# A change to a kernel

A Trainium2 kernel in raw Bass. Each change is traced through the code before it is run; then its result is given, and at the end why.

## The inputs

From the reference program:

~~~python
kernel_name = 'mk_xattn_ffn_d2_seqx_r8_7f602e'
~~~

The reference program's inputs, by name, type and shape:

~~~text
x: float32 [1, 1024, 128]
ctx_1024: float32 [1, 6404, 128]
mask_Bx1x1xS2_fk0: float32 [1, 1, 1, 6404]
L0_xattn_Wq: float32 [128, 128]
L0_xattn_bq: float32 [128]
L0_xattn_Wk: float32 [128, 128]
L0_xattn_bk: float32 [128]
L0_xattn_Wv: float32 [128, 128]
L0_xattn_bv: float32 [128]
L0_xattn_Wo: float32 [128, 128]
L0_xattn_bo: float32 [128]
L0_ffn_ws1: float32 [128, 128]
L0_ffn_bs1: float32 [128]
L0_ffn_ws2: float32 [128, 128]
L0_ffn_bs2: float32 [128]
L0_ffn_We1: float32 [31, 128, 128]
L0_ffn_Be1: float32 [31, 128]
L0_ffn_We2: float32 [31, 128, 128]
L0_ffn_Be2: float32 [31, 128]
L0_ffn_Wr: float32 [128, 31]
L0_ffn_br: float32 [31]
L1_xattn_w_sim: float32 [384]
L1_xattn_b_sim: float32 [1]
L1_xattn_W_qv: float32 [512, 128]
L1_xattn_b_qv: float32 [128]
L1_ffn_gate_w: float32 [128, 32]
L1_ffn_shared_gate_w: float32 [128, 256]
L1_ffn_shared_up_w: float32 [128, 256]
L1_ffn_shared_down_w: float32 [256, 128]
L1_ffn_routed_gate_w: float32 [32, 128, 256]
L1_ffn_routed_up_w: float32 [32, 128, 256]
L1_ffn_routed_down_w: float32 [32, 256, 128]
~~~

## The kernel

This version passes the check below. Parts that the changes do not touch are left out, as marked.

~~~python
from contextlib import ExitStack
import numpy as np
import concourse.bass as bass
from concourse import mybir
F32 = mybir.dt.float32
BF16 = mybir.dt.bfloat16
ALU = mybir.AluOpType
ACT = mybir.ActivationFunctionType
AX = mybir.AxisListType
P = 128
BANK = 512
TOKENS = 1024
DIM = 128
TT = TOKENS // P
KEYS = 6404
KT = -(-KEYS // P)
KEY_TAIL = KEYS - (KT - 1) * P
KPAD = KT * P
STEP_TILES = BANK // P
STEPS = -(-KT // STEP_TILES)
LAST_TILES = KT - (STEPS - 1) * STEP_TILES
HEADS = 16
DH = DIM // HEADS
GH = 4
GROUPS = HEADS // GH
STRIP = P // GH
SCALE = float(1.0 / np.sqrt(np.float32(DH)))
# ... lines 28 to 33 left out
HALF = TOKENS // 2
HT = HALF // P
UNITS = STEP_TILES * GH
LAST_UNITS = LAST_TILES * GH
PASS_UNITS = (STEPS - 1) * UNITS + LAST_UNITS
PROBS = 8
PV_LAG = 4
# ... lines 41 to 46 stand in the diff
    with engine.Fori(0, (STEPS - 3) // 2) as i:
        step(2 * i + 1, 1, STEP_TILES, i)
        step(2 * i + 2, 0, STEP_TILES, i + 1)
# ... lines 50 to 55 left out
def over_passes(engine, run):
    with engine.Fori(0, GROUPS - 1) as g:
# ... lines 58 to 63 left out
def build_program(nc, x, ctx_in, mask, wq, bq, wk, bk, wv, bv, wo, bo, ws1, bs1, ws2, bs2, we1, be1, we2, be2,
                  wr, br, w_sim, b_sim, w_qv, b_qv, gate_w, sh_gate, sh_up, sh_down, rt_gate, rt_up, rt_down, out):
    ctx = ExitStack()
    with ctx:
        def sb(name, shape, dt=F32):
            return ctx.enter_context(nc.sbuf_tensor(name, shape, dt))
        def sem(name):
            return ctx.enter_context(nc.semaphore(name))
        def dram(name, shape, dt):
            return nc.dram_tensor(name, shape, dt, kind="Internal").ap()
        experts0 = we1.shape[0]
        items0 = experts0 + 1
# ... lines 76 to 84 stand in the diff
        xn = sb("xn", [P, TT, DIM])
        xnT = sb("xnT", [P, TOKENS])
        turned = sb("turned", [P, TOKENS])
        c_nat = sb("c_nat", [P, KT, DIM])
        c_T = sb("c_T", [P, KPAD])
        v_nat = sb("v_nat", [P, KT, DIM])
        k_parts = sb("k_parts", [P, 3 * KPAD], BF16)
        sims = k_parts[:, 0:2 * KEYS].bitcast(F32)
        ke = [sb(f"ke{i}", [P, GH, BANK], BF16) for i in range(2)]
        km = [sb(f"km{i}", [P, GH, BANK], BF16) for i in range(2)]
        qe = [sb(f"qe{i}", [P, GH, HALF], BF16) for i in range(2)]
        qm = [sb(f"qm{i}", [P, GH, HALF], BF16) for i in range(2)]
        vs = [sb(f"vs{i}", [P, STEP_TILES, GH, STRIP]) for i in range(2)]
        probs = sb("probs", [P, PROBS, BANK])
# ... lines 99 to 101 left out
        zeros = sb("zeros", [P, BANK], BF16)
# ... lines 103 to 129 left out
        gates = sb("gates", [P, TT, 32])
        gatesT = acc_sb[0:32, :]
        gcol = sb("gcol", [P, 4, TT])
# ... lines 133 to 136 left out
        row_max = sb("row_max", [P, TT])
        ew = sb("ew", [P, P])
        w1s = ke[0][:, :, :].rearrange("p a b -> p (a b)").bitcast(F32)[:, 0:4 * P].rearrange("p (s n) -> p s n", s=4)
# ... lines 140 to 148 stand in the diff
        var_ready std_ready xn_ready turn_ready turn_copied
        ctxT_ready ctxT_copied k_ready k_read v_ready v_copied q_ready
        negmin_ready maskparts_ready kparts_ready qparts_ready mr_stored kst_mask qst_stored res_ready
        max_ready max_free negc_ready ct_ready cparts_ready run_maxed shift_chain den_ready at_ready o_ready
        weighed vs_free ke_free score_ready exp_done acc_copied vs_ready step_maxed
        qm_loaded qe_loaded crows_loaded ones_ready
        attn_ready x1_ready rl_ready lg_ready e_ready gates_ready gt_ready gt_copied b2_ready
# ... lines 156 to 162 stand in the diff
        kst_piece = [sem(f"kst_piece{i}") for i in range(len(PIECES))]
        kst_mask = sem("kst_mask_rows")
        kst_rest = sem("kst_rest")
        qe_loaded = [sem(f"qe_loaded{i}") for i in range(2)]
        qm_loaded = [sem(f"qm_loaded{i}") for i in range(2)]
        crows_loaded = [sem(f"crows_loaded{i}") for i in range(2)]
# ... lines 169 to 175 stand in the diff
        def col(v):
            return v.rearrange("(p a) -> p a", a=1)
        @block.sync
        def _(sp):
            sp.dma_start(x_nat[:, :, :], x[0].rearrange("(t p) d -> p t d", p=P)).then_inc(S["x_loaded"], 16)
            c_full = ctx_in[0, 0:(KT - 1) * P, :].rearrange("(t p) d -> p t d", p=P)
            for i in range(3):
                a, b = 16 * i, min(16 * i + 16, KT - 1)
                sp.dma_start(c_nat[:, a:b, :], c_full[:, a:b, :]).then_inc(ctx_loaded[i], 16)
            sp.dma_start(c_nat[:, 48:KT - 1, :], c_full[:, 48:KT - 1, :]).then_inc(ctx_loaded[3], 16)
            sp.wait_ge(S["tail_zeroed"], 1)
            sp.dma_start(c_nat[0:KEY_TAIL, KT - 1, :], ctx_in[0, (KT - 1) * P:KEYS, :]).then_inc(ctx_loaded[3], 16)
            loads = [(w_q[:, :], wq), (w_k[:, :], wk), (w_v[:, :], wv), (w_o[:, :], wo),
                     (cols[:, 0:1], col(bq)), (cols[:, 1:2], col(bk)), (bv_row[:, :], row(bv)), (bo_row[:, :], row(bo))]
            for dst, src in loads:
                sp.dma_start(dst, src).then_inc(S["w_loaded"], 16)
# ... lines 192 to 202 left out
            for dst, src in late:
                sp.dma_start(dst, src).then_inc(S["ffn_w_loaded"], 16)
# ... lines 205 to 208 left out
            for k in range(2):
                sp.dma_start(q_stack[:, ROW_MASK + 3 * k:ROW_MASK + 3 * k + 3, :],
                             const_rows[0:3 * HEADS, k * TOKENS:(k + 1) * TOKENS]).then_inc(S["qst_stored"], 16)
# ... lines 212 to 217 left out
            def store_keys(g, a, b, done):
                lo, hi = a * BANK, min(b * BANK, KPAD)
                for r, (part, _) in enumerate(PAIRS):
                    sp.dma_start(k_stack[g * GH:(g + 1) * GH, r * DH:(r + 1) * DH, lo:hi],
                                 k_parts[g * GH * DH:(g + 1) * GH * DH, part * KPAD + lo:part * KPAD + hi]).then_inc(done, 16)
# ... lines 223 to 236 left out
            def load_keys(dst, sems, g, s, slot, tiles):
# ... lines 238 to 257 left out
            def load_pass(g, half, more):
                N = 2 * g + half
                def step(s, slot, tiles, nth):
# ... lines 261 to 263 left out
                    sp.sem_inc(S["ke_free"], 1)
# ... lines 265 to 275 left out
                    load_qe(ng, nhalf)
                over_steps(sp, step)
# ... lines 278 to 283 stand in the diff
                for dst, src in sources:
                    sp.dma_start(dst, src).then_inc(wit_loaded[slot], 16)
            def routed(e, slot):
                load_item(e, slot, [
                    (w1s[:, slot, :], we1[bass.ds(e, 1), :, :].rearrange("a p n -> p (a n)")),
                    (w2s[:, slot, :], we2[bass.ds(e, 1), :, :].rearrange("a p n -> p (a n)")),
                    (b1s[:, slot:slot + 1], be1[bass.ds(e, 1), :].rearrange("a p -> p a"))])
            with sp.Fori(0, items0 // 4 - 1) as i:
                for k in range(4):
                    routed(4 * i + k, k)
# ... lines 294 to 314 stand in the diff
        def _(pool):
            pool.memset(ident[:, :], 0.0).then_inc(S["ident_done"], 1)
            pool.memset(c_nat[:, KT - 1, :], 0.0).then_inc(S["tail_zeroed"], 1)
            pool.memset(maskp[:, :], 3.0).then_inc(S["mask_padded"], 1)
            pool.wait_ge(S["ident_done"], 1)
            pool.affine_select(out=ident[:, :], in_=ident[:, :], compare_op=ALU.not_equal, fill=1.0, base=0,
                               pattern=[[-1, P]], channel_multiplier=1).then_inc(S["ident_done"], 1)
            pool.wait_ge(S["negmin_ready"], 1)
            pool.partition_all_reduce(small[:, 1:2], small[:, 0:1], P, bass.bass_isa.ReduceOp.max)\
# ... lines 324 to 327 left out
            pool.memset(zeros[:, :], 0.0)
            pool.memset(vs[0][:, :, :, :], 0.0)
            pool.memset(vs[1][:, :, :, :], 0.0).then_inc(S["slots_zeroed"], 1)
# ... lines 331 to 341 left out
            def stage(g, half, more):
                def step(s, slot, tiles, nth):
                    pool.wait_ge(S["weighed"], PASS_UNITS * (2 * g + half) + UNITS * before(s) + PROBS)
                    pool.sem_inc(S["vs_free"], 1)
                    src = v_nat[:, bass.ds(STEP_TILES * s, tiles), bass.ds(GH * DH * g, GH * DH)]
                    pool.tensor_copy(vs[slot][:, 0:tiles, :, 0:DH], src.rearrange("p t (h d) -> p t h d", d=DH))\
# ... lines 348 to 351 left out
            with pool.Fori(0, items0 // 4) as i:
                for k in range(4):
# ... lines 354 to 359 stand in the diff
                pool.tensor_copy(ew[:, :], turned[:, bass.ds(q * P, P)]).then_inc(S["ew_staged"], 1)
            with pool.Fori(0, TT) as q:
                stage_ew(q)
            pool.wait_ge(S["mrow_ready"], 1)
            pool.partition_all_reduce(small[:, 9:10], small[:, 8:9], P, bass.bass_isa.ReduceOp.max)\
                .then_inc(S["gmax_ready"], 1)
# ... lines 366 to 377 stand in the diff
            last.then_inc(S["turn_ready"], 1)
        @block.tensor
        def _(pe):
            pe.wait_ge(S["ident_done"], 2)
            def turn_ctx(s):
# ... lines 383 to 386 left out
                for k in range(key_tiles_of(s)):
                    last = pe.transpose(ps[:, s % 2, k * P:(k + 1) * P], c_nat[:, 4 * s + k, :], ident[:, :])
# ... lines 389 to 405 left out
            pe.wait_ge(S["turn_copied"], 2)
# ... lines 407 to 418 left out
            pe.sem_inc(S["weighed"], PROBS)
            pe.sem_inc(S["max_ready"], 1)
            def scores(U, u, slot, first, queries):
                t, h = u // GH, u % GH
                pe.wait_ge(S["exp_done"], U + u + (2 if slot == 0 and not first and u < 2 else 1))
# ... lines 424 to 438 left out
            def turn_shift(n):
                pe.wait_ge(S["negc_ready"], n + 1)
                pe.transpose(ps[0:GH * HT, 3, 0:P], neg_max[:, :], ident[:, :]).then_inc(S["ct_ready"], 1)
# ... lines 442 to 454 left out
            def run_pass(g, half, more):
# ... lines 456 to 468 left out
                def step(s, slot, tiles, nth):
                    units, U = tiles * GH, PASS_UNITS * N + UNITS * s
                    first, last = (isinstance(s, int) and s == k for k in (0, STEPS - 1))
# ... lines 472 to 506 left out
            pe.wait_ge(S["turn_copied"], 4)
# ... lines 508 to 513 left out
            pe.wait_ge(S["turn_copied"], 6)
# ... lines 515 to 529 left out
            pe.sem_inc(S["y_ready"], 8)
# ... lines 531 to 541 left out
            def item_weights(slot, turn_):
                pe.wait_ge(wit_loaded[slot], 48 * (turn_ + 1))
# ... lines 544 to 563 left out
            pe.wait_ge(S["turn_copied"], 8)
# ... lines 565 to 590 left out
            pe.sem_inc(S["sim_ready"], 1)
            pe.sem_inc(S["pt_ready"], 2)
            pe.sem_inc(S["hq_read"], 2)
# ... lines 594 to 615 left out
            pe.wait_ge(S["turn_copied"], 10)
            pe.wait_ge(S["wf_ready"], 2)
            for t in range(TT):
                cut = slice(t * P, (t + 1) * P)
                dst = ps[:, t // 4, (t % 4) * P:(t % 4 + 1) * P]
                pe.matmul(dst, xnT[:, cut], w_feat[:, 0, :], start=True, stop=False)
                pe.matmul(dst, turned[:, cut], w_feat[:, 1, :], start=False, stop=False)
                last = pe.matmul(dst, acc_sb[:, cut], w_feat[:, 2, :], start=False, stop=True)
            last.then_inc(S["f_ready"], 1)
            pe.wait_ge(S["xn_ready"], 4)
            turn(pe, xn, 6)
            pe.wait_ge(S["turn_copied"], 12)
            for t in range(TT):
# ... lines 629 to 675 stand in the diff
            def copy_turned(dst, bank):
                turns[0] += 1
                act.wait_ge(S["turn_ready"], turns[0])
                for half in range(2):
                    act.copy(dst[:, half * BANK:(half + 1) * BANK], ps[:, bank + half, :]).then_inc(S["turn_copied"], 1)
# ... lines 681 to 686 left out
            copy_turned(xnT, 6)
            for s in range(STEPS + 1):
                if s < STEPS:
                    w = key_tiles_of(s) * P
                    act.wait_ge(S["ctxT_ready"], s + 1)
                    act.copy(c_T[:, s * BANK:s * BANK + w], ps[:, s % 2, 0:w]).then_inc(S["ctxT_copied"], 1)
                if s:
# ... lines 694 to 702 left out
                    act.copy(v_nat[:, 4 * (s - 1):4 * (s - 1) + w // P, :],
                             ps[:, 4 + (s - 1) % 2, 0:w].rearrange("p (t n) -> p t n", n=DIM)).then_inc(S["v_copied"], 1)
            act.sem_inc(S["exp_done"], 3)
            act.wait_ge(S["qst_stored"], 16 * (len(PAIRS) + 2))
            def exp_pass(g, half, more):
                def step(s, slot, tiles, nth):
                    U = PASS_UNITS * (2 * g + half) + UNITS * s
                    first = isinstance(s, int) and s == 0
                    for u in range(tiles * GH):
                        act.wait_ge(S["score_ready"], U + u + 1)
                        act.wait_ge(S["weighed"], U + u + (1 + PROBS // 2 if first and u < PROBS // 2 else 1))
# ... lines 714 to 725 left out
            act.copy(gatesT[:, :], ps[0:32, 5:7, :].rearrange("p b n -> p (b n)")).then_inc(S["gt_copied"], 1)
            act.sem_inc(S["h_done"], 2)
# ... lines 728 to 741 left out
            def copy_sims(q, c):
                w = width(c)
                act.wait_ge(S["sim_ready"], STEPS * q + c + 2)
                act.copy(sims[:, c * BANK:c * BANK + w], ps[:, c % 2, 0:w]).then_inc(S["sim_copied"], 1)
            act.sem_inc(S["sim_copied"], 2)
# ... lines 747 to 758 left out
            with act.Fori(0, TT - 1) as q:
# ... lines 760 to 764 left out
            copy_turned(turned, 6)
            deviations()
            copy_turned(xnT, 6)
# ... lines 768 to 783 stand in the diff
            def link(ins):
                links[0] += 1
                ins.then_inc(S["chain"], 1)
                dve.wait_ge(S["chain"], links[0])
            norms = [0]
            def layernorm(src):
                norms[0] += 1
                for t in range(TT):
                    last = dve.bn_stats(stats[:, t, :], src[:, t, :])
                link(last)
                for t in range(TT):
                    last = dve.bn_aggr(mean_var[:, t, :], stats[:, t, :])
                link(last)
# ... lines 797 to 811 left out
            dve.memset(const_rows[:, TOKENS:2 * TOKENS], 0.0).then_inc(S["crow_done"], 1)
# ... lines 813 to 824 left out
            for half in range(2):
                dve.wait_ge(S["q_ready"], half + 1)
                cut = slice(half * BANK, (half + 1) * BANK)
# ... lines 828 to 833 left out
            for s in range(STEPS):
# ... lines 835 to 837 left out
                split(probs[:, s % 2, 0:w], probs[:, 5, 0:w], *parts).then_inc(S["kparts_ready"], 1)
                dve.wait_ge(S["kparts_ready"], s + 1)
            dve.sem_inc(S["max_free"], 2)
            dve.sem_inc(S["run_maxed"], 1)
            dve.sem_inc(S["o_ready"], 1)
            dve.sem_inc(S["acc_copied"], 1)
            def max_pass(n):
# ... lines 845 to 860 left out
                dve.tensor_scalar(neg_max[:, :], run_max[:, :], -1.0, None, ALU.mult).then_inc(S["negc_ready"], 1)
                dve.wait_ge(S["ct_ready"], n + 1)
                src = ps[0:GH * HT, 3, 0:P]
                hi, mid, lo = (shift_parts[:, a, :] for a in range(3))
                dve.tensor_copy(hi, src).then_inc(S["shift_chain"], 1)
                dve.wait_ge(S["shift_chain"], 3 * n + 1)
                dve.tensor_tensor(shift_f[:, :], src, hi, ALU.subtract).then_inc(S["shift_chain"], 1)
# ... lines 868 to 871 left out
            def normalise(g, half, n):
                dve.wait_ge(S["weighed"], PASS_UNITS * (n + 1) + PROBS)
                dve.tensor_copy(acc_sb[:, 0:HALF], ps[:, 7, :]).then_inc(S["acc_copied"], 1)
# ... lines 875 to 878 left out
                dve.tensor_tensor(xn[:, half * HT:(half + 1) * HT, bass.ds(GH * DH * g, GH * DH)]
                                  .rearrange("p t (h d) -> p t h d", d=DH), sums[:, :, :, 0:DH],
                                  rden[:, :, :].rearrange("p t (h a) -> p t h a", a=1).to_broadcast([P, HT, GH, DH]),
                                  ALU.mult).then_inc(S["o_ready"], 1)
# ... lines 883 to 907 left out
            dve.tensor_reduce(small[:, 24:32], lg[:, :, 0:E], AX.X, ALU.max, negate=True).then_inc(S["lg_ready"], 1)
# ... lines 909 to 919 left out
            dve.tensor_tensor(gates[:, :, 0:E], lg[:, :, 0:E], lg2[:, :, 0:E], ALU.subtract).then_inc(S["gates_ready"], 1)
            dve.wait_ge(S["b2_ready"], 1)
            link(dve.tensor_tensor(res[:, :, :], banks2(2), x_nat[:, :, :], ALU.add))
            dve.tensor_tensor(res[:, :, :], res[:, :, :], xn[:, :, :], ALU.add).then_inc(S["res1_ready"], 1)
            dve.wait_ge(S["res1_ready"], 1)
            dve.sem_inc(S["y_read"], 10)
            def add_items(i):
                for k in range(4):
                    dve.wait_ge(S["gcol_ready"], 4 * i + k + 1)
                    for half in range(2):
# ... lines 930 to 932 left out
                        for t in range(4):
                            tt = 4 * half + t
# ... lines 935 to 944 left out
            dve.wait_ge(S["turn_copied"], 8)
# ... lines 946 to 948 left out
            dve.sem_inc(S["pt_copied"], 2)
            dve.sem_inc(S["hq_ready"], 1)
# ... lines 951 to 957 left out
            def row_maximum(q):
                dve.wait_ge(S["cmax_ready"], STEPS * q + STEPS)
                dve.tensor_reduce(nmax1[:, 0:1], chunk_max[:, :], AX.X, ALU.max, negate=True).then_inc(S["nmax_ready"], 1)
                dve.wait_ge(S["nmax_ready"], q + 1)
                dve.tensor_copy(row_max[:, bass.ds(q, 1)], nmax1[:, 0:1]).then_inc(S["rmax_stored"], 1)
# ... lines 963 to 965 left out
            def co_tile(q, more):
# ... lines 967 to 979 left out
                dve.tensor_reduce(small[:, 4:5], dens[:, :], AX.X, ALU.add).then_inc(S["co_chain"], 1)
# ... lines 981 to 986 left out
                dve.tensor_scalar(res[:, bass.ds(q, 1), :].rearrange("p a n -> p (a n)"), ps[:, 4, 0:P], small[:, 5:6],
                                  None, ALU.mult).then_inc(S["hq_ready"], 1)
# ... lines 989 to 994 left out
            link(dve.tensor_tensor(row_max[:, :], rc, row_max[:, :], ALU.subtract))
            link(dve.tensor_scalar(row_max[:, :], row_max[:, :], bsim_row[:, 0:1], None, ALU.add))
            dve.tensor_reduce(small[:, 8:9], row_max[:, :], AX.X, ALU.max).then_inc(S["mrow_ready"], 1)
            dve.wait_ge(S["gmax_ready"], 1)
            dve.tensor_scalar(small[:, 12:13], small[:, 9:10], -1.0, None, ALU.mult).then_inc(S["gneg_ready"], 1)
            dve.wait_ge(S["bsum_ready"], 1)
            link(dve.reciprocal(small[:, 13:14], small[:, 11:12]))
            dve.tensor_scalar(small[:, 16:24], small[:, 16:24], small[:, 13:14], None, ALU.mult).then_inc(S["batt_ready"], 1)
            dve.wait_ge(S["hc_ready"], 1)
            link(dve.tensor_copy(small[:, 14:15], ps[:, 5, 64:65]))
            dve.scalar_tensor_tensor(out=w_feat[:, 0, :], in0=w_feat[:, 3, :], scalar=small[:, 14:15], in1=w_feat[:, 0, :],
                                     op0=ALU.mult, op1=ALU.add).then_inc(S["wf_ready"], 1)
            dve.wait_ge(S["turn_copied"], 10)
# ... lines 1008 to 1013 stand in the diff
            for j in range(7):
                dve.memset(lg[:, :, E1 + j:E1 + j + 1], -1e30 * (j + 1))
                dve.memset(sel8[:, :, 1 + j:2 + j], -1e30 * (j + 1))
            link(dve.tensor_copy(lg[:, :, 0:E1], ps[:, 4, 0:TT * 32].rearrange("p (t e) -> p t e", e=32)))
            for t in range(TT):
                last = dve.max(top8[:, t, :], lg[:, t, 0:E1])
            link(last)
            dve.tensor_copy(sel8[:, :, 0:1], top8[:, :, 0:1]).then_inc(S["top1_ready"], 1)
            dve.wait_ge(S["top1_ready"], 1)
            for t in range(TT):
# ... lines 1024 to 1060 stand in the diff
        'L1_xattn_W_qv', 'L1_xattn_b_qv', 'L1_ffn_gate_w', 'L1_ffn_shared_gate_w', 'L1_ffn_shared_up_w',
        'L1_ffn_shared_down_w', 'L1_ffn_routed_gate_w', 'L1_ffn_routed_up_w', 'L1_ffn_routed_down_w']
_OUTS = [((1, 1024, 128), 'float32')]
# ... lines 1064 to 1080 left out
~~~

## The check

Each version is built for the chip and then run in the instruction-level simulator with its race detector on. The run must end, and the outputs must be finite and agree with the reference within bounds. A version can fail by a data race, a semaphore race, a deadlock, NaN or inf, wrong values, a read of memory that it has not written, or a refusal by the build. The simulator fills memory that was never written with NaN and refuses most reads of bytes that still belong to an earlier tile.

## Change 1, to the kernel above

~~~diff
--- before.py
+++ after.py
@@ -41,6 +41,7 @@
 SCORE_BANKS = 3
 PAIRS_STEP = GH * HT // 2
 PASS_PAIRS = STEPS * PAIRS_STEP
+RING = 8
 PIECES = [(0, 4), (4, 8), (8, 12), (12, 13)]
 def over_steps(engine, step):
     step(0, 0, STEP_TILES, 0)
@@ -76,9 +77,12 @@
         inter1 = sh_gate.shape[1]
         blocks1 = inter1 // P
         experts1 = rt_gate.shape[0]
+        tiles1 = -(-((TOKENS - experts1) // P + experts1) // RING) * RING
         k_stack = dram("k_stack", [HEADS, ROWS, KPAD], BF16)
         q_stack = dram("q_stack", [HEADS, ROWS, TOKENS], BF16)
         mask_rows = dram("mask_rows", [6, KPAD], BF16)
+        xs_sorted = dram("xs_sorted", [tiles1 * P, DIM], F32)
+        y_sorted = dram("y_sorted", [tiles1 * P, DIM], F32)
         ident = sb("ident", [P, P])
         x_nat = sb("x_nat", [P, TT, DIM])
         res = sb("res", [P, TT, DIM])
@@ -140,9 +144,35 @@
         w2s = ke[1][:, :, :].rearrange("p a b -> p (a b)").bitcast(F32)[:, 0:4 * P].rearrange("p (s n) -> p s n", s=4)
         hid = [probs[:, i, :] for i in range(2)]
         v_flat = v_nat[:, :, :].rearrange("p t n -> p (t n)")
-        wgs = v_flat[:, 0:4 * inter1].rearrange("p (s n) -> p s n", s=4)
-        wus = v_flat[:, 4 * inter1:8 * inter1].rearrange("p (s n) -> p s n", s=4)
-        wds = v_flat[:, 8 * inter1:12 * inter1].rearrange("p (s b n) -> p s b n", s=4, b=blocks1)
+        spare = k_parts[:, 2 * KPAD:3 * KPAD].bitcast(F32)
+        sh_gu = spare[:, 0:2 * inter1]
+        sh_d = spare[:, 2 * inter1:3 * inter1].rearrange("p (b n) -> p b n", b=blocks1)
+        xs_in = spare[:, 3 * inter1:3 * inter1 + RING * DIM].rearrange("p (s n) -> p s n", s=RING)
+        wgu = v_flat[:, 0:RING * 2 * inter1].rearrange("p (s n) -> p s n", s=RING)
+        wd = v_flat[:, RING * 2 * inter1:RING * 3 * inter1].rearrange("p (s b n) -> p s b n", s=RING, b=blocks1)
+        route0, route1 = (v[:, :, :, :].rearrange("p a b n -> p (a b n)") for v in vs)
+        tri = route0[:, 0:P]
+        ones = route0[:, P:2 * P]
+        fill_steps = route0[:, 2 * P:2 * P + TT]
+        tile_ids = route0[0:1, 3 * P:3 * P + tiles1]
+        tile_expert_f = route0[0:1, 3 * P + tiles1:3 * P + 2 * tiles1]
+        below = probs[:, 4:6, :].rearrange("p a n -> p (a n)")[:, 0:experts1 * experts1]\
+            .rearrange("p (e f) -> p e f", e=experts1)
+        pair_f = probs[:, 6:8, :].rearrange("p a n -> p (a n)")[:, 0:experts1 * experts1]\
+            .rearrange("p (e f) -> p e f", e=experts1)
+        tile_f = probs[:, 2:5, :].rearrange("p a n -> p (a n)")[0:1, 0:tiles1 * experts1]\
+            .rearrange("p (j e) -> p j e", j=tiles1)
+        counted = (TT + 1) * experts1
+        count = route1[:, 0:counted].rearrange("p (t e) -> p t e", e=experts1)
+        starts = route1[:, counted:counted + 4 * experts1]\
+            .rearrange("p (a e) -> p a e", e=experts1)
+        tile_expert = sb("tile_expert", [1, tiles1], mybir.dt.int32)
+        slot_f = sb("slot_f", [P, TT])
+        slot_of = sb("slot_of", [P, TT], mybir.dt.uint32)
+        xsT_t = [probs[:, 3, i * P:(i + 1) * P] for i in range(2)]
+        silu_t = [probs[:, 0, i * inter1:(i + 1) * inter1] for i in range(2)]
+        hid_t = [probs[:, 1, i * inter1:(i + 1) * inter1] for i in range(2)]
+        hidT_t = [probs[:, 2, i * inter1:(i + 1) * inter1] for i in range(2)]
         ps = ctx.enter_context(nc.psum_tensor("ps", [P, 8, BANK], F32))
         names = """ident_done tail_zeroed mask_padded minmask_done crow_done slots_zeroed
         x_loaded w_loaded mask_loaded ffn_w_loaded chain
@@ -156,7 +186,9 @@
         h_ready h_done y_ready y_read gcol_ready
         ew_ready ew_staged ew_free sim_ready sim_copied nmax_ready p_ready pt_ready pt_copied hq_ready hq_read
         rc_ready mrow_ready gmax_ready bexp_ready bsum_ready batt_ready hc_ready wf_ready f_ready x3_ready
-        lg1_ready sg_ready xs_ready gates1_ready gu_ready sg_done hd_ready y1_ready y1_read gcol1_ready
+        lg1_ready sg_ready xs_ready gates1_ready gu_ready sg_done hd_ready y1_ready y1_read
+        route_const xs_zeroed rank_ready slots_ready experts_ready scattered y_stored gathered
+        xt_ready xt_copied t_gu_ready t_sg_done t_hd_ready ht_ready ht_copied down_done y_copied sh_loaded
         res1_ready xn_attn out_stored cmax_ready rmax_stored co_chain gneg_ready top1_ready score1_ready""".split()
         S = {n: sem(n) for n in names}
         ctx_loaded = [sem(f"ctx_loaded{i}") for i in range(4)]
@@ -169,7 +201,7 @@
         ke_loaded = [sem(f"ke_loaded{i}") for i in range(2)]
         km_loaded = [sem(f"km_loaded{i}") for i in range(2)]
         wit_loaded = [sem(f"wit_loaded{i}") for i in range(4)]
-        wit1_loaded = [sem(f"wit1_loaded{i}") for i in range(4)]
+        tile_loaded = [sem(f"tile_loaded{i}") for i in range(RING)]
         block = ctx.enter_context(nc.Block())
         def row(v):
             return v.rearrange("(a n) -> a n", a=1).to_broadcast([P, v.shape[0]])
@@ -278,6 +310,9 @@
                 if more:
                     load_shift(ng, nhalf)
             over_passes(sp, load_pass)
+            zero_rows = zeros[:, 0:2 * DIM].bitcast(F32).rearrange("p (a n) -> p a n", a=1)
+            sp.dma_start(xs_sorted.rearrange("(j p) n -> p j n", p=P), zero_rows.to_broadcast([P, tiles1, DIM]))\
+              .then_inc(S["xs_zeroed"], 16)
             sp.wait_ge(S["attn_ready"], 1)
             def load_item(e, slot, sources):
                 sp.wait_ge(S["y_ready"], 2 * e + 2)
@@ -294,21 +329,33 @@
             for k in range(3):
                 routed(items0 - 4 + k, k)
             load_item(items0 - 1, 3, [(w1s[:, 3, :], ws1), (w2s[:, 3, :], ws2), (b1s[:, 3:4], col(bs1))])
+            for dst, src in [(sh_gu[:, 0:inter1], sh_gate), (sh_gu[:, inter1:2 * inter1], sh_up),
+                             (sh_d, sh_down.rearrange("(b p) n -> p b n", p=P))]:
+                sp.dma_start(dst, src).then_inc(S["sh_loaded"], 16)
             sp.wait_ge(S["f_ready"], 1)
-            def load_item1(e, slot, g_src, u_src, d_src):
-                sp.wait_ge(S["y1_ready"], 2 * e + 2)
-                sp.dma_start(wgs[:, slot, :], g_src).then_inc(wit1_loaded[slot], 16)
-                sp.dma_start(wus[:, slot, :], u_src).then_inc(wit1_loaded[slot], 16)
-                sp.dma_start(wds[:, slot, :, :], d_src).then_inc(wit1_loaded[slot], 16)
-            def routed1(e, slot):
-                load_item1(e + 1, slot, rt_gate[bass.ds(e, 1), :, :].rearrange("a p n -> p (a n)"),
-                           rt_up[bass.ds(e, 1), :, :].rearrange("a p n -> p (a n)"),
-                           rt_down[bass.ds(e, 1), :, :].rearrange("a (b p) n -> p (a b) n", p=P))
-            load_item1(0, 0, sh_gate, sh_up, sh_down.rearrange("(b p) n -> p b n", p=P))
-            with sp.Fori(0, experts1 // 4) as i:
-                for k in range(4):
-                    routed1(4 * i + k, (k + 1) % 4)
-            sp.wait_ge(S["y1_read"], 2 * (experts1 + 1) + 10)
+            sp.wait_ge(S["experts_ready"], 1)
+            sp.wait_ge(S["scattered"], 16 * TT)
+            def load_tile(j, slot):
+                e = nc.values_load(tile_expert[0:1, bass.ds(j, 1)], engines=(mybir.EngineType.SP,), min_val=0,
+                                   max_val=experts1 - 1)
+                sp.wait_ge(S["down_done"], j + 1)
+                for dst, src in [(xs_in[:, slot, :], xs_sorted[bass.ds(j * P, P), :]),
+                                 (wgu[:, slot, 0:inter1], rt_gate[bass.ds(e, 1), :, :].rearrange("a p n -> p (a n)")),
+                                 (wgu[:, slot, inter1:2 * inter1], rt_up[bass.ds(e, 1), :, :].rearrange("a p n -> p (a n)")),
+                                 (wd[:, slot, :, :], rt_down[bass.ds(e, 1), :, :].rearrange("a (b p) n -> p (a b) n", p=P))]:
+                    sp.dma_start(dst, src).then_inc(tile_loaded[slot], 16)
+            def store_ring(i):
+                sp.wait_ge(S["y_copied"], RING * i + RING + 2)
+                sp.dma_start(y_sorted[bass.ds(i * (RING * P), RING * P), :].rearrange("(k p) n -> p k n", p=P),
+                             c_nat[:, bass.ds(i * RING, RING), :]).then_inc(S["y_stored"], 16)
+            for k in range(RING):
+                load_tile(k, k)
+            with sp.Fori(0, tiles1 // RING - 1) as i:
+                for k in range(RING):
+                    load_tile(RING * i + RING + k, k)
+                store_ring(i)
+            store_ring(tiles1 // RING - 1)
+            sp.wait_ge(S["y1_read"], 4)
             sp.dma_start(out[0].rearrange("(t p) d -> p t d", p=P), x_nat[:, :, :]).then_inc(S["out_stored"], 16)
             sp.wait_ge(S["out_stored"], 16)
         @block.gpsimd
@@ -354,6 +401,17 @@
                     pool.wait_ge(S["y_read"], 2 * (4 * i + k) + 4)
                     pool.tensor_copy(gcol[:, k, :], gates[:, :, bass.ds(4 * i + k, 1)].rearrange("p t a -> p (t a)"))\
                         .then_inc(S["gcol_ready"], 1)
+            pool.memset(ones[:, :], 1.0)
+            pool.memset(tri[:, :], 1.0).then_inc(S["route_const"], 1)
+            pool.memset(below, 1.0).then_inc(S["route_const"], 1)
+            pool.iota(fill_steps[:, :], pattern=[[P, TT]], base=0, channel_multiplier=0, allow_small_or_imprecise_dtypes=True)
+            pool.iota(tile_ids[:, :], pattern=[[1, tiles1]], base=0, channel_multiplier=0,
+                      allow_small_or_imprecise_dtypes=True).then_inc(S["route_const"], 1)
+            pool.wait_ge(S["route_const"], 3)
+            pool.affine_select(out=tri[:, :], in_=tri[:, :], compare_op=ALU.is_gt, fill=0.0, base=0,
+                               pattern=[[1, P]], channel_multiplier=-1)
+            pool.affine_select(out=below, in_=below, compare_op=ALU.is_gt, fill=0.0, base=0,
+                               pattern=[[1, experts1], [-1, experts1]], channel_multiplier=0).then_inc(S["route_const"], 1)
             pool.wait_ge(S["ew_ready"], 1)
             def stage_ew(q):
                 pool.wait_ge(S["sim_ready"], STEPS * q + 1)
@@ -366,12 +424,17 @@
             pool.wait_ge(S["bexp_ready"], 1)
             pool.partition_all_reduce(small[:, 11:12], small[:, 10:11], P, bass.bass_isa.ReduceOp.add)\
                 .then_inc(S["bsum_ready"], 1)
-            pool.wait_ge(S["gates1_ready"], 1)
-            with pool.Fori(0, experts1 // 4) as i:
-                for k in range(4):
-                    pool.wait_ge(S["y1_read"], 2 * (4 * i + k) + 6)
-                    pool.tensor_copy(gcol[:, (k + 1) % 4, :], gates[:, :, bass.ds(4 * i + k, 1)].rearrange("p t a -> p (t a)"))\
-                        .then_inc(S["gcol1_ready"], 1)
+            pool.wait_ge(S["xs_zeroed"], 16)
+            pool.wait_ge(S["xs_ready"], 1)
+            pool.wait_ge(S["slots_ready"], 1)
+            for t in range(TT):
+                pool.indirect_dma_start(xs_sorted, bass.IndirectOffsetOnAxis(ap=slot_of[:, t:t + 1], axis=0),
+                                        res[:, t, :], None).then_inc(S["scattered"], 16)
+            pool.wait_ge(S["y_stored"], 16 * (tiles1 // RING))
+            for t in range(TT):
+                pool.indirect_dma_start(turned[:, t * P:(t + 1) * P], None, y_sorted,
+                                        bass.IndirectOffsetOnAxis(ap=slot_of[:, t:t + 1], axis=0))\
+                    .then_inc(S["gathered"], 16)
         def turn(pe, src, banks):
             for t in range(TT):
                 last = pe.transpose(ps[:, banks + t // 4, (t % 4) * P:(t % 4 + 1) * P], src[:, t, :], ident[:, :])
@@ -629,47 +692,76 @@
                 last = pe.matmul(ps[:, 4, t * 32:(t + 1) * 32], xnT[:, t * P:(t + 1) * P], w_gate1[:, :],
                                  start=True, stop=True)
             last.then_inc(S["lg1_ready"], 1)
-            pe.wait_ge(S["xs_ready"], 1)
-            turn(pe, res, 6)
-            pe.wait_ge(S["turn_copied"], 14)
-            def gate_up(n, half, blk, slot, tokens):
+            def gate_up(n, half, blk):
                 pe.wait_ge(S["hd_ready"], n + 1)
                 cut = slice(half * HALF, (half + 1) * HALF)
-                pe.matmul(ps[:, 2 * blk, :], wgs[:, slot, blk * P:(blk + 1) * P], tokens[:, cut], start=True, stop=True)
-                pe.matmul(ps[:, 2 * blk + 1, :], wus[:, slot, blk * P:(blk + 1) * P], tokens[:, cut], start=True, stop=True)\
-                  .then_inc(S["gu_ready"], 1)
-            def down(m, half, slot):
-                pe.wait_ge(S["hd_ready"], blocks1 * (m + 1) + 2)
-                pe.wait_ge(S["y1_read"], m + 9)
+                pe.matmul(ps[:, 2 * blk, :], sh_gu[:, blk * P:(blk + 1) * P], xnT[:, cut], start=True, stop=True)
+                pe.matmul(ps[:, 2 * blk + 1, :], sh_gu[:, inter1 + blk * P:inter1 + (blk + 1) * P], xnT[:, cut],
+                          start=True, stop=True).then_inc(S["gu_ready"], 1)
+            def down(half):
+                pe.wait_ge(S["hd_ready"], blocks1 * (half + 1) + 2)
                 for t in range(4):
                     for blk in range(blocks1):
                         last = pe.matmul(ps[:, 4 + half, t * P:(t + 1) * P], probs[:, 4 + 2 * half + blk, t * P:(t + 1) * P],
-                                         wds[:, slot, blk, :], start=(blk == 0), stop=(blk == blocks1 - 1))
+                                         sh_d[:, blk, :], start=(blk == 0), stop=(blk == blocks1 - 1))
                 last.then_inc(S["y1_ready"], 1)
-            def item1(e, slot, turn_, tokens, nxt):
-                for half in range(2):
-                    m = 2 * e + half
-                    if half == 0:
-                        gate_up(blocks1 * (m + 1), 1, 0, slot, tokens)
-                        gate_up(blocks1 * (m + 1) + 1, 1, 1, slot, tokens)
-                    elif nxt is not None:
-                        nslot, nturn = nxt
-                        pe.wait_ge(wit1_loaded[nslot], 48 * (nturn + 1))
-                        gate_up(blocks1 * (m + 1), 0, 0, nslot, turned)
-                        gate_up(blocks1 * (m + 1) + 1, 0, 1, nslot, turned)
-                    down(m, half, slot)
-            pe.sem_inc(S["y1_ready"], 8)
-            pe.wait_ge(wit1_loaded[0], 48)
-            for blk in range(blocks1):
-                gate_up(blk, 0, blk, 0, xnT)
-            item1(0, 0, 0, xnT, (1, 0))
-            with pe.Fori(0, experts1 // 4 - 1) as i:
-                for k in range(4):
-                    item1(4 * i + k + 1, (k + 1) % 4, i, turned, ((k + 2) % 4, i + (1 if k >= 2 else 0)))
-            last_i = experts1 // 4 - 1
-            for k in range(4):
-                item1(4 * last_i + k + 1, (k + 1) % 4, last_i, turned,
-                      ((k + 2) % 4, last_i + (1 if k >= 2 else 0)) if k < 3 else None)
+            pe.wait_ge(S["sh_loaded"], 48)
+            gate_up(0, 0, 0)
+            gate_up(1, 0, 1)
+            pe.wait_ge(S["route_const"], 4)
+            pe.wait_ge(S["gates1_ready"], 1)
+            pe.matmul(ps[:, 6, 0:TT * experts1], tri[:, :], gates[:, :, :].rearrange("p t e -> p (t e)"), start=True, stop=True)
+            pe.matmul(ps[:, 7, 0:TT * experts1], ones[:, :], gates[:, :, :].rearrange("p t e -> p (t e)"), start=True, stop=True)\
+              .then_inc(S["rank_ready"], 1)
+            gate_up(2, 1, 0)
+            gate_up(3, 1, 1)
+            down(0)
+            down(1)
+            def turn_tokens(j, slot, k, turn_):
+                pe.wait_ge(tile_loaded[slot], 64 * (turn_ + 1))
+                pe.wait_ge(S["xt_copied"], j + 1)
+                pe.transpose(ps[:, 6 + k % 2, 0:P], xs_in[:, slot, :], ident[:, :]).then_inc(S["xt_ready"], 1)
+            def tile_gate_up(j, slot, k):
+                pe.wait_ge(S["xt_copied"], j + 3)
+                pe.wait_ge(S["t_hd_ready"], j + 1)
+                pe.matmul(ps[:, k % 2, :], xsT_t[k % 2], wgu[:, slot, :], start=True, stop=True).then_inc(S["t_gu_ready"], 1)
+            def turn_hidden(j, k):
+                pe.wait_ge(S["t_hd_ready"], j + 3)
+                pe.wait_ge(S["ht_copied"], j + 1)
+                for blk in range(blocks1):
+                    last = pe.transpose(ps[:, 2 + k % 2, blk * P:(blk + 1) * P], hid_t[k % 2][:, blk * P:(blk + 1) * P],
+                                        ident[:, :])
+                last.then_inc(S["ht_ready"], 1)
+            def tile_down(j, slot, k):
+                pe.wait_ge(S["ht_copied"], j + 3)
+                pe.wait_ge(S["y_copied"], j + 1)
+                for blk in range(blocks1):
+                    last = pe.matmul(ps[:, 4 + k % 2, 0:P], hidT_t[k % 2][:, blk * P:(blk + 1) * P], wd[:, slot, blk, :],
+                                     start=(blk == 0), stop=(blk == blocks1 - 1))
+                last.then_inc(S["down_done"], 1)
+            def ring(i, first, last):
+                for k in range(RING):
+                    j = RING * i + k
+                    if not (last and k == RING - 1):
+                        tile_gate_up(j + 1, (k + 1) % RING, k + 1)
+                    if not (last and k >= RING - 2):
+                        turn_tokens(j + 2, (k + 2) % RING, k, i + (1 if k >= RING - 2 else 0))
+                    turn_hidden(j, k)
+                    if not (first and k == 0):
+                        tile_down(j - 1, (k - 1) % RING, k + 1)
+            pe.sem_inc(S["down_done"], RING)
+            pe.sem_inc(S["xt_ready"], 2)
+            pe.sem_inc(S["t_gu_ready"], 2)
+            pe.sem_inc(S["ht_ready"], 2)
+            pe.wait_ge(S["y1_read"], 2)
+            turn_tokens(0, 0, 0, 0)
+            turn_tokens(1, 1, 1, 0)
+            tile_gate_up(0, 0, 0)
+            ring(0, True, False)
+            with pe.Fori(1, tiles1 // RING - 1) as i:
+                ring(i, False, False)
+            ring(tiles1 // RING - 1, False, True)
+            tile_down(tiles1 - 1, RING - 1, 1)
         @block.scalar
         def _(act):
             turns = [0]
@@ -768,16 +860,32 @@
             act.wait_ge(S["top1_ready"], 1)
             act.activation(small[:, 48:56], top8[:, :, 0:1].rearrange("p t a -> p (t a)"), ACT.Sigmoid)\
                .then_inc(S["score1_ready"], 1)
-            copy_turned(turned, 6)
             act.sem_inc(S["sg_done"], 2)
-            def silus(n, blk):
+            for n in range(2 * blocks1):
+                blk = n % blocks1
                 act.wait_ge(S["gu_ready"], n + 1)
                 act.wait_ge(S["hd_ready"], n + 1)
                 act.activation(probs[:, blk, :], ps[:, 2 * blk, :], ACT.Silu).then_inc(S["sg_done"], 1)
-            with act.Fori(0, experts1 + 1) as e:
-                for half in range(2):
-                    for blk in range(blocks1):
-                        silus(2 * blocks1 * e + blocks1 * half + blk, blk)
+            act.sem_inc(S["xt_copied"], 2)
+            act.sem_inc(S["t_sg_done"], 2)
+            act.wait_ge(S["y1_read"], 2)
+            def copy_tokens(j, k):
+                act.wait_ge(S["xt_ready"], j + 3)
+                act.wait_ge(S["t_gu_ready"], j + 1)
+                act.copy(xsT_t[k % 2], ps[:, 6 + k % 2, 0:P]).then_inc(S["xt_copied"], 1)
+            def ring_values(i, last):
+                for k in range(RING):
+                    j = RING * i + k
+                    act.wait_ge(S["t_gu_ready"], j + 3)
+                    act.wait_ge(S["t_hd_ready"], j + 1)
+                    act.activation(silu_t[k % 2], ps[:, k % 2, 0:inter1], ACT.Silu).then_inc(S["t_sg_done"], 1)
+                    if not (last and k >= RING - 2):
+                        copy_tokens(j + 2, k)
+            copy_tokens(0, 0)
+            copy_tokens(1, 1)
+            with act.Fori(0, tiles1 // RING - 1) as i:
+                ring_values(i, False)
+            ring_values(tiles1 // RING - 1, True)
         @block.vector
         def _(dve):
             links = [0]
@@ -1008,6 +1116,7 @@
             dve.tensor_tensor(acc_sb[:, :], xnT[:, :], turned[:, :], ALU.mult).then_inc(S["wf_ready"], 1)
             dve.wait_ge(S["f_ready"], 1)
             link(dve.tensor_tensor(x_nat[:, :, :], banks2(0), x_nat[:, :, :], ALU.add))
+            dve.sem_inc(S["hd_ready"], 2)
             layernorm(x_nat)
             dve.wait_ge(S["lg1_ready"], 1)
             E1 = experts1
@@ -1024,37 +1133,77 @@
                 last = dve.match_replace(lg2[:, t, 0:E1 + 7], sel8[:, t, :], lg[:, t, 0:E1 + 7], 3e38)
             link(last)
             dve.tensor_scalar(gates[:, :, 0:E1], lg2[:, :, 0:E1], 3e38, None, ALU.is_equal).then_inc(S["gates1_ready"], 1)
-            dve.memset(gcol[:, 0, :], 1.0)
             dve.wait_ge(S["score1_ready"], 1)
             dve.tensor_tensor(res[:, :, :], xn[:, :, :],
                               small[:, 48:56].rearrange("p (t a) -> p t a", a=1).to_broadcast([P, TT, DIM]), ALU.mult)\
                .then_inc(S["xs_ready"], 1)
-            dve.wait_ge(S["xs_ready"], 1)
-            dve.sem_inc(S["hd_ready"], 2)
-            dve.sem_inc(S["y1_read"], 10)
-            def item1(e, slot):
-                for half in range(2):
-                    for blk in range(blocks1):
-                        n = 2 * blocks1 * e + blocks1 * half + blk
-                        dve.wait_ge(S["sg_done"], n + 3)
-                        dve.wait_ge(S["y1_ready"], 2 * e + half + 7)
-                        dve.tensor_tensor(probs[:, 4 + 2 * half + blk, :], probs[:, blk, :], ps[:, 2 * blk + 1, :], ALU.mult)\
-                           .then_inc(S["hd_ready"], 1)
-                for half in range(2):
-                    m = 2 * e + half
-                    dve.wait_ge(S["y1_ready"], m + 9)
-                    dve.wait_ge(S["y1_read"], m + 9)
-                    for t in range(4):
-                        tt = 4 * half + t
-                        last = dve.scalar_tensor_tensor(out=x_nat[:, tt, :], in0=ps[:, 4 + half, t * P:(t + 1) * P],
-                                                        scalar=gcol[:, slot, tt:tt + 1], in1=x_nat[:, tt, :],
-                                                        op0=ALU.mult, op1=ALU.add)
-                    last.then_inc(S["y1_read"], 1)
-            item1(0, 0)
-            with dve.Fori(0, experts1 // 4) as i:
-                for k in range(4):
-                    dve.wait_ge(S["gcol1_ready"], 4 * i + k + 1)
-                    item1(4 * i + k + 1, (k + 1) % 4)
+            dve.wait_ge(S["rank_ready"], 1)
+            dve.wait_ge(S["route_const"], 4)
+            totals = ps[:, 7, 0:TT * E1].rearrange("p (t e) -> p t e", e=E1)
+            link(dve.memset(count[:, 0, :], 0.0))
+            for t in range(TT):
+                link(dve.tensor_tensor(count[:, t + 1, :], totals[:, t, :], count[:, t, :], ALU.add))
+            fills_of = pair_f[:, 0:TT, :].rearrange("p t e -> p (t e)").rearrange("p (e t) -> p e t", t=TT)
+            link(dve.tensor_tensor(fills_of, count[:, TT, :].rearrange("p (e a) -> p e a", a=1).to_broadcast([P, E1, TT]),
+                                   fill_steps[:, :].rearrange("p (a t) -> p a t", a=1).to_broadcast([P, E1, TT]), ALU.is_gt))
+            link(dve.tensor_reduce(starts[:, 0, :], fills_of, AX.X, ALU.add))
+            link(dve.tensor_tensor(pair_f, starts[:, 0:1, :].to_broadcast([P, E1, E1]), below, ALU.mult))
+            link(dve.tensor_reduce(starts[:, 1, :], pair_f, AX.X, ALU.add))
+            link(dve.tensor_scalar(starts[:, 3, :], starts[:, 1, :], float(P), None, ALU.mult))
+            place = pair_f[:, 0:TT, :]
+            link(dve.tensor_tensor(place, ps[:, 6, 0:TT * E1].rearrange("p (t e) -> p t e", e=E1), count[:, 0:TT, :], ALU.add))
+            link(dve.tensor_tensor(place, place, starts[:, 3:4, :].to_broadcast([P, TT, E1]), ALU.add))
+            link(dve.tensor_tensor(place, place, gates[:, :, :], ALU.mult))
+            link(dve.tensor_reduce(slot_f[:, :], place, AX.X, ALU.add))
+            dve.tensor_copy(slot_of[:, :], slot_f[:, :]).then_inc(S["slots_ready"], 1)
+            link(dve.tensor_tensor(starts[:, 2, :], starts[:, 1, :], starts[:, 0, :], ALU.add))
+            link(dve.tensor_tensor(tile_f, starts[0:1, 2:3, :].to_broadcast([1, tiles1, E1]),
+                                   tile_ids[:, :].rearrange("p (j a) -> p j a", a=1).to_broadcast([1, tiles1, E1]), ALU.is_le))
+            link(dve.tensor_reduce(tile_expert_f[:, :], tile_f, AX.X, ALU.add))
+            link(dve.tensor_scalar(tile_expert_f[:, :], tile_expert_f[:, :], float(E1 - 1), None, ALU.min))
+            dve.tensor_copy(tile_expert[:, :], tile_expert_f[:, :]).then_inc(S["experts_ready"], 1)
+            for half in range(2):
+                for blk in range(blocks1):
+                    dve.wait_ge(S["sg_done"], blocks1 * half + blk + 3)
+                    dve.tensor_tensor(probs[:, 4 + 2 * half + blk, :], probs[:, blk, :], ps[:, 2 * blk + 1, :], ALU.mult)\
+                       .then_inc(S["hd_ready"], 1)
+            for half in range(2):
+                dve.wait_ge(S["y1_ready"], half + 1)
+                dve.tensor_tensor(x_nat[:, 4 * half:4 * half + 4, :], ps[:, 4 + half, :].rearrange("p (t n) -> p t n", n=DIM),
+                                  x_nat[:, 4 * half:4 * half + 4, :], ALU.add).then_inc(S["y1_read"], 1)
+            dve.sem_inc(S["t_hd_ready"], 2)
+            dve.sem_inc(S["ht_copied"], 2)
+            dve.sem_inc(S["y_copied"], 2)
+            def multiply(j, k):
+                dve.wait_ge(S["t_sg_done"], j + 3)
+                dve.wait_ge(S["ht_ready"], j + 1)
+                dve.tensor_tensor(hid_t[k % 2], silu_t[k % 2], ps[:, k % 2, inter1:2 * inter1], ALU.mult)\
+                   .then_inc(S["t_hd_ready"], 1)
+            def copy_hidden(j, k):
+                dve.wait_ge(S["ht_ready"], j + 3)
+                dve.wait_ge(S["down_done"], j - 1 + RING)
+                dve.tensor_copy(hidT_t[k % 2], ps[:, 2 + k % 2, 0:inter1]).then_inc(S["ht_copied"], 1)
+            def copy_outputs(j, k):
+                dve.wait_ge(S["down_done"], j + 1 + RING)
+                dve.tensor_copy(c_nat[:, bass.ds(j, 1), :].rearrange("p a n -> p (a n)"), ps[:, 4 + k % 2, 0:P])\
+                   .then_inc(S["y_copied"], 1)
+            def ring_steps(i, first):
+                for k in range(RING):
+                    j = RING * i + k
+                    multiply(j, k)
+                    copy_hidden(j, k)
+                    if not (first and k == 0):
+                        copy_outputs(j - 1, k + 1)
+            ring_steps(0, True)
+            with dve.Fori(1, tiles1 // RING) as i:
+                ring_steps(i, False)
+            copy_outputs(tiles1 - 1, 1)
+            dve.wait_ge(S["gathered"], 16 * TT)
+            for half in range(2):
+                cut = slice(4 * half, 4 * half + 4)
+                dve.wait_ge(S["y1_read"], 1 + half)
+                dve.tensor_tensor(x_nat[:, cut, :], turned[:, half * HALF:(half + 1) * HALF].rearrange("p (t n) -> p t n", n=DIM),
+                                  x_nat[:, cut, :], ALU.add).then_inc(S["y1_read"], 1)
 _INS = ['x', 'ctx_1024', 'mask_Bx1x1xS2_fk0', 'L0_xattn_Wq', 'L0_xattn_bq', 'L0_xattn_Wk', 'L0_xattn_bk', 'L0_xattn_Wv',
         'L0_xattn_bv', 'L0_xattn_Wo', 'L0_xattn_bo', 'L0_ffn_ws1', 'L0_ffn_bs1', 'L0_ffn_ws2', 'L0_ffn_bs2', 'L0_ffn_We1',
         'L0_ffn_Be1', 'L0_ffn_We2', 'L0_ffn_Be2', 'L0_ffn_Wr', 'L0_ffn_br', 'L1_xattn_w_sim', 'L1_xattn_b_sim',
~~~

### Trace

1. The diff in order.
 - `RING = 8` and `tiles1` are added, with DRAM tensors `xs_sorted` and `y_sorted` of `tiles1*P` rows.
 - New views are cut from `v_flat`, from the last third of `k_parts` (`spare`), from `vs` (`route0`, `route1`) and from `probs`. New tensors are `tile_expert`, `slot_f` and `slot_of`.
 - About 17 semaphores are added, `gcol1_ready` goes, and `wit1_loaded[4]` becomes `tile_loaded[8]`.
 - SP zeroes `xs_sorted`, loads the shared weights, loads tiles by expert index, and stores rings.
 - Pool builds constants, scatters 8 times and gathers 8 times.
 - PE runs the shared expert, the rank matmuls (banks 6, 7) and the tile pipeline (banks 0-7).
 - ACT and DVE follow the same pipeline. DVE also computes slots and tile experts.

2. Shapes. `lg[:, :, 0:E1]` copied from a view with `e=32` fixes experts1 at 32. `blocks1` is 2 from the `probs[:, 4 + 2*half + blk]` layout, so inter1 is 256. tiles1 = ceil((992//128 + 32)/8)*8 = ceil(39/8)*8 = 40. The most tiles that 1024 tokens over 32 experts can need is 39, so 40 suffices.

3. Do the views fit and stay disjoint? `v_flat` has 51*128 = 6528 floats, and `wgu` plus `wd` end at 6144. `spare` has 3264 floats, and `xs_in` ends at 768+1024 = 1792. `sims` ends at bf16 column 12808, below 2*KPAD = 13056. `route0` ends at 384+80 = 464 of 512 and `route1` at 288+128 = 416. `below` and `pair_f` take 1024 each. `tile_f` takes 1280 of 1536, reaching `probs[4]` columns 0:256, inside `below`. The last read of `below` is the linked `ALU.mult` into `pair_f`, and `tile_f` is written later on DVE. All fit. SBUF growth is about 224 bytes.

4. Pool constants. They are written after the `gcol` loop, whose `y_read` waits come after attention, so `vs` is free. `ones` has no increment, but the `tri` memset behind it does. The Trainium skill ("GPSIMD Engine Reference") says each core takes its own 16 partitions of every instruction and starts N+1 when its share of N is done, so a later completion covers the earlier memset. `route_const` reaches 3, Pool waits, both selects run, then 4. `tri` keeps 1 where i > p, giving an exclusive rank. `below[e,f]` keeps 1 where f < e, giving exclusive starts. Does the second attention layer write `probs[4:6]` afterwards? Those lines are left out, so nothing printed shows a clobber.

5. Routing arithmetic. `count[t+1] = totals[t] + count[t]`, with totals equal on every partition. `fills_of` counts t with count > 128t: for count 0 it is 0, for 1 it is 1, for 129 it is 2. Starts times 128 plus rank plus the count of earlier token tiles, masked by the one-hot gates, gives a unique slot below 5120, exact in fp32. Tile j takes the number of experts whose end <= j, clamped to 31. Every RAW step goes through `link` or is followed by a named increment. Layouts and values are right.

6. Shared expert. DVE adds 2 to `hd_ready` after the linked read of banks 0-1. `gate_up(0,1)` need 1 and 2. The rank matmuls then need `route_const` 4 and `gates1_ready`, and neither depends on later PE work. Is bank 6 still being copied by ACT? PE had waited `turn_copied` 12. `gate_up(2,3)` need 3 and 4, products one and two. Silu n=2 also needs 3, so `probs[0]` is free. `down(0)` needs 4 and `down(1)` needs 6. DVE reads bank 4 at `y1_ready` 1 and bank 5 at 2. No cycle.

7. Handover to the tile pipeline. DVE's bare `sem_inc` calls could run before its last bank-5 read has ended. Would PE overwrite bank 5? PE and ACT both wait `y1_read` 2, attached to that very instruction. It also covers bank 6/7 reads and the `probs` regions reused as `xsT_t`, `silu_t`, `hid_t` and `hidT_t`. Closed.

8. Pipeline counts. Start values: `xt_ready`, `xt_copied`, `t_gu_ready`, `t_sg_done`, `t_hd_ready`, `ht_ready`, `ht_copied`, `y_copied` = 2 and `down_done` = 8.
 - j=0: transpose into bank 6 needs `xt_copied` 1. The copy needs `xt_ready` 3. `tile_gate_up` needs `xt_copied` 3 and `t_hd_ready` 1.
 - j=17 (k=1): gate_up into bank 1 needs `t_hd_ready` 18, which multiply(15) gives, and that follows silu(15). `silu_t[1]` is rewritten at `t_hd_ready` 18, and `hid_t[1]` at `ht_ready` 18, from turn_hidden(15). `copy_hidden(17)` needs `down_done` 24, which is down(15). `tile_down(17)` needs `y_copied` 18, from copy 15.
 - j=39: `tile_down(39, 7, 1)` uses bank 5 and `hidT_t[1]`. `copy_outputs(39, 1)` needs `down_done` 48. Parity agrees because 8 is even.
 ACT and DVE touch bank k%2 in turn, through `t_sg_done`.

9. Could SP and PE block each other? `load_tile(8)` needs `down_done` 9, tile 0's down. PE's down(7) comes after gate_up(9) and turn_tokens(10), whose loads need downs 0 to 2. `load_tile(15)` needs down(7). `store_ring(0)` needs `y_copied` 10, the copy of output 7, which DVE makes after copy_hidden(8); those loads are issued before the store. The last ring skips gate_up at k=7 and turn_tokens at k>=6, and ACT mirrors that. No deadlock.

10. Loads. Four DMAs give 64 per turn, and a slot's next turn starts only after the former tile's down, so the threshold counts one finished set. `turn_` is i, plus one for k>=6, matching slots 0 and 1 of the next ring. `tile_expert` is written before `experts_ready`, which SP waits on before reading it.

11. DRAM. The zeroing writes all 5120 rows, and Pool waits `xs_zeroed` 16, `xs_ready` and `slots_ready`. SP reads after `scattered` 128. Five stores give `y_stored` 80, covering every row, before the gathers. The eight scatters are unordered among themselves. Do they collide? The slots of step 5 are unique, so no row is shared. The Trainium skill ("DMA: Bandwidth & Descriptors") demands unique indices within one DMA, also met.

12. Ending. `turned` was last read before `f_ready`. DVE waits `gathered` 128, then `y1_read` 1 and 2 for the shared sums, and SP stores at 4. `c_nat` index 39 is below 51. The one-hot gate needs no scaling, since the score is already in `res`.

13. Weighing. No fault is found in the printed lines. The riskiest new accesses are the concurrent scatters into `xs_sorted`, closed by unique slots and by `sp.wait_ge(S["scattered"], 16 * TT)`. The early `below` in `probs[4:6]` rests on lines left out. The forecast is a pass.

Verdict before the run: it passes the check (chance of passing: 77 in 100).

### Result

The version passed the check.

## Why change 1 passed

A near version deadlocked:

~~~text
DeadlockException: Deadlock detected!
simulate(): machine quiescent with 21 timeline(s) still parked — deadlock:
  Core 0: PE waits for DVE, DVE waits for PE.
  The program has branches, so an instruction said to be still to come may never run.
  Core 0: PE is stuck at I-5341 (Matmult, kernel.py:698): hd_ready (Sem194) is 0 and must be >= 1. DVE I-9368 (EventSemaphore, just before kernel.py:1169) would add 2, but comes 25 instructions after I-9321, where DVE is stuck; 4 more instructions would add to it.
[cut]
~~~

From that version to this one:

~~~diff
--- before.py
+++ after.py
@@ -356,5 +356,5 @@
                 store_ring(i)
             store_ring(tiles1 // RING - 1)
-            sp.wait_ge(S["y1_read"], 2 + 10 + 2)
+            sp.wait_ge(S["y1_read"], 4)
             sp.dma_start(out[0].rearrange("(t p) d -> p t d", p=P), x_nat[:, :, :]).then_inc(S["out_stored"], 16)
             sp.wait_ge(S["out_stored"], 16)
@@ -754,5 +754,5 @@
             pe.sem_inc(S["t_gu_ready"], 2)
             pe.sem_inc(S["ht_ready"], 2)
-            pe.wait_ge(S["y1_read"], 2 + 10)
+            pe.wait_ge(S["y1_read"], 2)
             turn_tokens(0, 0, 0, 0)
             turn_tokens(1, 1, 1, 0)
@@ -869,5 +869,5 @@
             act.sem_inc(S["xt_copied"], 2)
             act.sem_inc(S["t_sg_done"], 2)
-            act.wait_ge(S["y1_read"], 2 + 10)
+            act.wait_ge(S["y1_read"], 2)
             def copy_tokens(j, k):
                 act.wait_ge(S["xt_ready"], j + 3)
@@ -1117,4 +1117,5 @@
             dve.wait_ge(S["f_ready"], 1)
             link(dve.tensor_tensor(x_nat[:, :, :], banks2(0), x_nat[:, :, :], ALU.add))
+            dve.sem_inc(S["hd_ready"], 2)
             layernorm(x_nat)
             dve.wait_ge(S["lg1_ready"], 1)
@@ -1162,6 +1163,4 @@
             link(dve.tensor_scalar(tile_expert_f[:, :], tile_expert_f[:, :], float(E1 - 1), None, ALU.min))
             dve.tensor_copy(tile_expert[:, :], tile_expert_f[:, :]).then_inc(S["experts_ready"], 1)
-            dve.sem_inc(S["hd_ready"], 2)
-            dve.sem_inc(S["y1_read"], 10)
             for half in range(2):
                 for blk in range(blocks1):
@@ -1203,5 +1202,5 @@
             for half in range(2):
                 cut = slice(4 * half, 4 * half + 4)
-                dve.wait_ge(S["y1_read"], 11 + half)
+                dve.wait_ge(S["y1_read"], 1 + half)
                 dve.tensor_tensor(x_nat[:, cut, :], turned[:, half * HALF:(half + 1) * HALF].rearrange("p (t n) -> p t n", n=DIM),
                                   x_nat[:, cut, :], ALU.add).then_inc(S["y1_read"], 1)
~~~

The easiest place to break is the crossing of PE and DVE around the rank matmuls. PE issues `gate_up(0, 0, 0)` and `gate_up(1, 0, 1)` first. They wait for `hd_ready` 1 and 2, and only after them does a matmul carry `.then_inc(S["rank_ready"], 1)`. DVE waits for `rank_ready` 1 before its routing steps, and its four shared-expert products come later still. So the first two units of `hd_ready` must come before that wait on DVE. In this version `dve.sem_inc(S["hd_ready"], 2)` stands before `layernorm(x_nat)`, directly behind the linked read of `banks2(0)`. It therefore releases banks 0 and 1 only once they have been read.

The near version had the same increment behind the `experts_ready` copy. Its message shows PE at I-5341 with `hd_ready` 0 where 1 is needed. The increment of 2, I-9368, comes 25 instructions after DVE's stuck I-9321, likely the `rank_ready` wait, since the message does not name it. The "4 more instructions" fit the four products. The deciding rule comes from the code: each engine's stream is in order, so a credit needed to produce a signal may not stand behind the wait for that signal.

The `y1_read` offset of 10 was removed consistently from increment and waits, and does not explain the deadlock.

On a chip. No chip run of this version is shown, and a pass in the simulator leaves that open.

The trace in hindsight. The forecast was right. Step 6 decided it: it places the increment of 2 right after the linked read of banks 0-1, gives the first two `gate_up` calls their thresholds 1 and 2, and has the rank matmuls depend on no later PE work. It did not spell out DVE's `rank_ready` wait as the other half of a possible cycle, and step 13 named the scatters as riskiest instead. Step 4 left open whether the second attention layer overwrites `below` in `probs[4:6]`, on left-out lines; the pass settles that for the simulated run only.

To carry over. When a change puts a new producer behind matmuls that wait on a credit, check that the consumer engine gives that credit before it waits for the producer's signal, and only after its last read of the banks being released.
